# A change to a kernel

A Trainium2 kernel in Tile. Each change is traced through the code before it is run; then its result is given, and at the end why.

## The inputs

From the reference program:

~~~python
kernel_name = 'mk_decoder_preln_d2_seqx_r4_5f9f77'
~~~

The reference program's inputs, by name, type and shape:

~~~text
x: float32 [8, 112, 512]
ctx_2048: float32 [8, 375, 512]
mask_BxS2_ik0: int32 [8, 375]
mask_BxS2_bk0: bool [8, 375]
L0_attn_wq: float32 [512, 512]
L0_attn_bq: float32 [512]
L0_attn_wk: float32 [512, 512]
L0_attn_bk: float32 [512]
L0_attn_wv: float32 [512, 512]
L0_attn_bv: float32 [512]
L0_attn_wo: float32 [512, 512]
L0_attn_bo: float32 [512]
L0_xattn_Wq: float32 [512, 512]
L0_xattn_bq: float32 [512]
L0_xattn_Wk: float32 [512, 512]
L0_xattn_bk: float32 [512]
L0_xattn_Wv: float32 [512, 512]
L0_xattn_bv: float32 [512]
L0_xattn_Wo: float32 [512, 512]
L0_xattn_bo: float32 [512]
L0_xattn_ln_gamma: float32 [512]
L0_xattn_ln_beta: float32 [512]
L0_xattn_residual_scale: float32 []
L0_ffn_ln1_w: float32 [512]
L0_ffn_ln2_w: float32 [512]
L0_ffn_Wq: float32 [512, 4096]
L0_ffn_Wk: float32 [512, 512]
L0_ffn_Wv: float32 [512, 512]
L0_ffn_Wo: float32 [4096, 512]
L0_ffn_Wr: float32 [512, 32]
L0_ffn_expert_bias: float32 [32]
L0_ffn_Wg: float32 [32, 512, 256]
L0_ffn_Wu: float32 [32, 512, 256]
L0_ffn_Wd: float32 [32, 256, 512]
L0_ffn_Wsg: float32 [512, 256]
L0_ffn_Wsu: float32 [512, 256]
L0_ffn_Wsd: float32 [256, 512]
L1_attn_Wq: float32 [512, 512]
L1_attn_Wk: float32 [512, 512]
L1_attn_Wv: float32 [512, 512]
L1_attn_Wo: float32 [512, 512]
L1_attn_learnable_bias: float32 [32, 256]
L1_attn_softmax_offset: float32 [32]
L1_xattn_norm_w: float32 [512]
L1_xattn_wq: float32 [512, 512]
L1_xattn_wk: float32 [512, 512]
L1_xattn_wv: float32 [512, 512]
L1_xattn_wo: float32 [512, 512]
L1_xattn_wg: float32 [512, 512]
L1_ffn_w_gate: float32 [2048, 512]
L1_ffn_w_up: float32 [2048, 512]
L1_ffn_w_down: float32 [512, 2048]
~~~

## The kernel

This version passes the check below. Parts that the changes do not touch are left out, as marked.

~~~python
from contextlib import ExitStack, contextmanager
from functools import partial
from itertools import chain
import numpy as np
import concourse.bass as bass
import concourse.tile as tile
from concourse import mybir
from concourse._compat import with_exitstack
from concourse.masks import make_causal_mask, make_identity
FP = mybir.dt.float32
BF = mybir.dt.bfloat16
U8 = mybir.dt.uint8
# ... lines 13 to 17 left out
P = 128
B, S, D = 8, 112, 512
S2 = 375
NT = B * S
NTT = NT // P
HALF = NT // 2
HB = B // 2
KC = D // P
NKC = 3
KEYS = S2 // NKC
TAIL = 96
EARLY = S2 - TAIL
NEXP, NI, TOPK = 32, 256, 8
NBLK_MIN = NT * TOPK // P
NBLK = (NT * TOPK - NEXP) // P + NEXP
NWB = 6
NROWS = 4
SLOTS_MIN = 66
SLOTS = -(-NBLK // NWB) * NWB
# ... lines 37 to 40 left out
def decoder(ctx: ExitStack, tc: tile.TileContext, a, out: bass.AP):
# ... lines 42 to 58 left out
    V, A, G, T = (Engine(e) for e in (nc.vector, nc.scalar, nc.gpsimd, nc.tensor))
# ... lines 60 to 68 left out
    sm = ctx.enter_context(tc.tile_pool(name="sm", bufs=3))
    rowp = ctx.enter_context(tc.tile_pool(name="rowp", bufs=3))
    work = [None]
    ps = ctx.enter_context(tc.tile_pool(name="ps", bufs=2, space=PSUM))
    @contextmanager
    def phase(name, waits="pool"):
        with tc.tile_pool(name=name, bufs=1, reuse_waits=waits) as stay, tc.tile_pool(
            name=f"{name}w", bufs=2, reuse_waits=waits
        ) as w:
            work[0] = w
            yield stay
    bank = [ps.tile([P, 512], FP, tag=f"bank{i}", name=f"bank{i}", bufs=1) for i in range(8)]
    turns = {"mm": 0, "sc": 0, "tp": 0}
    def turn(what):
        turns[what] += 1
        return turns[what] % 2
# ... lines 85 to 97 left out
    def four_heads(lhs, rhs, m, n):
        for c in range(KC):
            for j in range(4):
                rows = slice(32 * j, 32 * j + 32)
# ... lines 102 to 153 left out
    def row_scales(src, root=rsqrt, terms=(ONCE,)):
# ... lines 155 to 160 left out
    def normed(dst, src, mvr, scale=None):
        V.tensor_scalar(dst, src, mvr[:, 0:1], mvr[:, 2:3] if scale is None else scale,
                        ALU.subtract, ALU.mult)
    def transpose_tile(hT, src, t, weight=None):
# ... lines 165 to 187 left out
        pp = mm_ps()
# ... lines 189 to 194 left out
    def project_T_all(dst, hT, w, bias=None):
# ... lines 196 to 210 left out
    def value_tile(rows, nh, dh, tag, chunks=1):
# ... lines 212 to 247 left out
        pp = mm_ps()
        matmul_k(pp, lambda k: hT[:, k, t * P : (t + 1) * P], lambda k: w[:, k, :], n)
        return pp
    def self_values(hT, w, b, va, nh, dh, bias=None):
        pp = mm_ps()
        matmul_k(pp[:S, :], lambda k: hT[:, k, b * S : (b + 1) * S], lambda k: w[:, k, :])
        src = pp[:S, :].rearrange("p (h e) -> p h e", e=dh)
# ... lines 255 to 260 left out
    def normed_exps(scores, scale, less, n):
        probs = []
# ... lines 263 to 293 left out
    def all_of(pieces):
        while True:
            try:
                next(pieces)
            except StopIteration as end:
                return end.value
    def l0_self_attention():
        wq, wk_, wv, wo = (load_w(a[n], n) for n in ("a0_wq", "a0_wk", "a0_wv", "a0_wo"))
        with phase("a0") as p0:
# ... lines 303 to 308 left out
            qT = p0.tile([P, KC, NT], FP, tag="qT", name="qT")
            kT = p0.tile([P, KC, NT], FP, tag="kT", name="kT")
            oT = p0.tile([P, KC, NT], FP, tag="oT", name="oT")
            def project(half):
                for dst, w, bias in ((qT, wq, bq0), (kT, wk_, bk0)):
                    for c in range(KC):
                        pp = project_T(hT, w, c, half)
                        A.activation(dst[:, c, half * HALF : (half + 1) * HALF], pp, AF.Identity,
                                     bias=bias[:, c : c + 1])
# ... lines 318 to 337 left out
            for b in range(B):
                tok = slice(b * S, (b + 1) * S)
                scores = four_heads(lambda c: qT[:, c, tok], lambda c: kT[:, c, tok], S, S)
                probs = normed_exps(scores, 32.0**-0.5, lambda j: causal4, S)
                va = values(b)
                next(beside)
                if waiting is not None:
                    averages_of(oT, *waiting)
                    finished[0] = b
                next(beside)
                waiting = b, va, probs
            averages_of(oT, *waiting)
# ... lines 350 to 388 left out
    def any_early():
        with tc.tile_pool(name="early", bufs=1) as tmp:
            return counted_early(tmp)
    def counted_early(tmp):
# ... lines 393 to 401 left out
        rows = tmp.tile([KEYS, 1], FP, tag="emr", name="emr")
# ... lines 403 to 405 left out
        pp = sc_ps()
# ... lines 407 to 437 left out
    def l0_cross_attention(early, y):
        wq, wk_, wv, wo = (load_w(a[n], n) for n in ("c0_wq", "c0_wk", "c0_wv", "c0_wo"))
        with phase("c0") as p0:
            qT = p0.tile([P, KC, NT], FP, tag="qT", name="qT")
# ... lines 442 to 471 left out
            oT = p0.tile([P, KC, NT], FP, tag="oT", name="oT")
            project_T_all(qT, hT, wq, bq1)
            hT = new_hT()
            def project_out(t, bank, root):
                pp = bank()
                matmul_k(pp, lambda k: oT[:, k, t * P : (t + 1) * P], lambda k: wo[:, k, :])
                d = work[0].tile([P, D], FP, tag="d", name="d")
# ... lines 479 to 489 left out
            LATE = 4
            def queries_by_head(b):
                qbd = work[0].tile([P, KC, 4, S], FP, tag="kbd", name="qbd", bufs=1)
                for c in range(KC):
                    block_diagonal(qbd[:, c], qT[:, c, b * S : (b + 1) * S], mask4, 4)
# ... lines 495 to 502 left out
            def finish(b, po):
                turn_outputs(oT, b, outputs(po), tp_ps())
            def from_last_keys(stay):
# ... lines 506 to 511 left out
                V.tensor_scalar_mul(bvs[TAIL:, :], bvs[TAIL:, :], float(EARLY))
# ... lines 513 to 518 left out
                for pT in pTs:
                    A.activation(pT[TAIL:].rearrange("p c q -> p (c q)"), far[TAIL:, :], AF.Exp)
                vas = [stay.tile([TAIL + 1, 16, 33], FP, tag=f"vat{i}", name=f"vat{i}")
                       for i in range(2)]
                for va in vas:
                    G.memset(va[:TAIL, :, 32:33], 1.0)
                    G.memset(va[TAIL:, :, 32:33], float(EARLY))
# ... lines 526 to 535 left out
                def average(b, va):
                    for j in range(4):
                        pT = pTs[4 * (b % 2) + j]
                        for c in range(KC):
                            h = 4 * c + j
                            T.matmul(po[h // 8][:S, h % 8 * 33 : h % 8 * 33 + 33], pT[:, c, :],
# ... lines 542 to 544 left out
                tiles = [early_tile(t) for t in range(LATE)]
                def go_on(t):
                    if 0 <= t < LATE:
                        next(tiles[t], None)
                with in_order():
                    for b in range(B):
                        scores = four_heads(lambda c: kT[:, c, b, :],
                                            lambda c: qT[:, c, b * S : (b + 1) * S], TAIL, S)
                        for j, sc in enumerate(scores):
                            pT = pTs[4 * (b % 2) + j][:TAIL]
                            V.tensor_scalar(pT, sc, -lim, lim, ALU.max, ALU.min)
                            A.activation(pT, pT, AF.Exp, bias=mbias[:, b : b + 1],
                                         scale=mscale[:, b : b + 1])
                        go_on(b - 5)
                        va = values(b)
                        if turning is not None:
                            turn_outputs(oT, *turning, tp_ps())
# ... lines 562 to 564 left out
                        if waiting is not None:
# ... lines 566 to 568 left out
                    turn_outputs(oT, *turning, tp_ps())
                    turning = average(*waiting)
                    go_on(LATE - 1)
                    go_on(LATE - 1)
                    turn_outputs(oT, *turning, tp_ps())
            def from_all_keys():
                mbias, mscale = mask_terms(a["c0_mask"], KEYS, B * NKC, "ma")
                for b in range(B):
# ... lines 577 to 581 left out
                    for c in range(KC):
                        pT = work[0].tile([KEYS, NKC, 4, S], FP, tag="pTx", name="pTx", bufs=1)
                        for kc in range(NKC):
                            i = b * NKC + kc
                            sc = sc_ps()
                            T.matmul(
# ... lines 588 to 592 left out
                            A.activation(e, e, AF.Exp, bias=mbias[:, i : i + 1],
                                         scale=mscale[:, i : i + 1])
                        if pending is not None:
# ... lines 596 to 599 left out
                for t in range(LATE):
# ... lines 601 to 603 left out
            late = [(all_of(project_out(t, mm_ps, rsqrt)), t) for t in range(LATE, NTT)]
        return hT, late
    def by_early(early, name, last_keys, all_keys):
        n = nc.values_load(early[0:1, 0:1], min_val=0, max_val=B * S2)
        outer = work[0]
        with tc.If(n < 1) as no_early:
            with tc.tile_pool(name=f"{name}s", bufs=1) as stay, tc.tile_pool(name=f"{name}t", bufs=2) as w:
                work[0] = w
                last_keys(stay)
        with no_early.Else():
            with tc.tile_pool(name=f"{name}a", bufs=2) as w:
                work[0] = w
                all_keys()
        work[0] = outer
    far_keys = tc.dram_tile([P, KC, B, TAIL], FP, name="far_keys")
    far_values = tc.dram_tile([TAIL, B, D], FP, name="far_values")
    def last_contexts(pool, half):
        cT = pool.tile([P, HB, KC, TAIL], FP, tag=f"cTk{half}", name=f"cTk{half}")
        for i in range(HB):
            nc.sync.dma_start(cT[:, i], a["ctxT"][half * HB + i][:, :, EARLY:])
# ... lines 624 to 636 left out
        pp = tp_ps()
# ... lines 638 to 643 left out
    def block_norm(y, t, root):
# ... lines 645 to 650 left out
        A.activation(y[t], x[t], AF.Identity, bias=shift, scale=mvr[:, 2:3])
        return xn
    def l0_block(yp, y, hT, late):
        weights = tc.dram_tile([NEXP * P, 3 * KC * NI], FP, name="weights")
        accs = [tc.dram_tile([NT + P, D], FP, name=f"acc{i}") for i in range(2)]
# ... lines 656 to 659 left out
    def rope_halves(dst, pp):
        src = pp.rearrange("p (b q) -> p b q", q=S)
        d = dst.rearrange("p (b q) -> p b q", q=S)
        V.tensor_tensor(d, src, cos0.unsqueeze(1).to_broadcast([P, HB, S]), ALU.mult)
        qs = work[0].tile([P, HB, S], FP, tag="qs", name="qs")
# ... lines 665 to 670 left out
    def l0_block_attention(y, hT, late, weights, prepare):
        wk_, wv = load_w(a["f0_wk"], "f0_wk"), load_w(a["f0_wv"], "f0_wv")
        with phase("f0", "tile") as p0:
            kT = p0.tile([P, 4, NT], FP, tag="kT", name="kT")
            def new_queries(hg):
                qT = p0.tile([P, 4, NT], FP, tag="qT", name="qT", bufs=2)
                return qT, load_w(a["f0_wq"][hg], "f0_wq")
            def project_queries(qT, wq, i):
                half, j = i // 4, i % 4
                rope_halves(qT[:, j, half * HALF : (half + 1) * HALF], project_T(hT, wq, j, half))
            qT, wq = new_queries(0)
            v = p0.tile([S, B, D], FP, tag="v", name="v")
            for half in range(2):
                for g in range(4):
                    rope_halves(kT[:, g, half * HALF : (half + 1) * HALF], project_T(hT, wk_, g, half))
                for j in range(4):
                    project_queries(qT, wq, 4 * half + j)
# ... lines 688 to 694 left out
            def probabilities(hg, qT, b):
                sc = sc_ps()
                tok = slice(b * S, (b + 1) * S)
                for j in range(4):
                    T.matmul(
                        sc[:S, j * S : (j + 1) * S], qT[:, j, tok], kT[:, hg // 2, tok],
                        start=True, stop=True,
                    )
                s = work[0].tile([S, 4, S], FP, tag="s", name="s", bufs=4)
# ... lines 704 to 717 left out
            def average(hg, oT, b, s):
# ... lines 719 to 721 left out
                T.matmul(
# ... lines 723 to 725 left out
                A.copy(
                    oT[:, :, b * S : (b + 1) * S], po[:, : 4 * S].rearrange("p (j q) -> p j q", j=4)
                )
            def project_out(oT, wo, t):
                V.tensor_tensor(y[t], y[t], project_rows(oT, wo, t), ALU.add)
            halves = [a[n].rearrange("e p k n -> (e p) (k n)") for n in ("e0_wg", "e0_wu", "e0_wd")]
            def gather_weights(step, s):
                r = slice(step * P // 2, (step + 1) * P // 2)
                nc.sync.dma_start(weights[step * P // 2 : step * P // 2 + 1, :: KC * NI], s[:1, 0, :3])
                for i, src in enumerate(halves):
                    nc.sync.dma_start(weights[r, i * KC * NI : (i + 1) * KC * NI], src[r, :])
            waiting, finished = [], []
            for hg in range(8):
                wo = load_w(a["f0_wo"][hg], "f0_wo")
                oT = p0.tile([P, 4, NT], FP, tag="oT", name="oT", bufs=2)
# ... lines 741 to 744 left out
                for b in range(B):
                    waiting.append((hg, oT, b, probabilities(hg, qT, b)))
# ... lines 747 to 751 left out
                    if b < NTT:
                        finished.append((oT, wo, b))
                    if len(finished) > LAG:
                        project_out(*finished.pop(0))
                qT = qT_next
# ... lines 757 to 760 left out
    def rmsnorm_rows_T(hT, rows, src, weight):
        for t in range(NTT):
            sq = sc_ps()
            c = sm.tile([P, 2], FP, tag="rms", name="rms", bufs=8)
            A.activation(sq, src[t], AF.Square, scale=D**-0.5, accum_out=c[:, 0:1])
# ... lines 766 to 768 left out
            nc.sync.dma_start(rows[t * P : (t + 1) * P, :D], xn)
            transpose_tile(hT, xn, t, weight)
    def expert_constants(pool, accs):
# ... lines 772 to 775 left out
        wgus = wp.tile([P, 2, KC, NI], FP, tag="w", name="wgus")
# ... lines 777 to 779 left out
        nc.sync.dma_start(wds, a["e0_wsd"])
        zero = normed_rows()
        G.memset(zero, 0.0)
        for acc in accs:
            nc.sync.dma_start(acc[NT:, :], zero)
# ... lines 785 to 790 stand in the diff
            wr, ebias, wgus, wds = constants
            def counted(name, rows, n, base, step, mult, dtype=FP, pool=None):
                c = (pool or sp).tile([rows, n], dtype, tag=name, name=name)
                G.iota(c, pattern=[[step, n]], base=base, channel_multiplier=mult,
                       allow_small_or_imprecise_dtypes=True)
# ... lines 796 to 798 left out
            G.iota(buffer, pattern=[[0, SLOTS // NWB], [1, NWB]], base=0, channel_multiplier=0,
                   allow_small_or_imprecise_dtypes=True)
            turn = sp.tile([P, SLOTS], FP, tag="turn", name="turn")
            G.iota(turn, pattern=[[1, SLOTS // NWB], [0, NWB]], base=0, channel_multiplier=0,
                   allow_small_or_imprecise_dtypes=True)
            steps = counted("steps", P, (SLOTS - SLOTS_MIN) // NWB, SLOTS_MIN, NWB, 0)
# ... lines 805 to 807 left out
            spare = counted("spare", P, 1, NT, 1, 1)
            ones = sp.tile([P, P], BF, tag="ones", name="ones")
            G.memset(ones, 1.0)
            before = sp.tile([P, P], BF, tag="before", name="before")
# ... lines 812 to 823 left out
                nc.sync.dma_start(accs[0][t * P : (t + 1) * P, :], y[t])
            lg = mm_ps()
            for t in range(NTT):
                matmul_k(lg[:, t * NEXP : (t + 1) * NEXP],
                         lambda k: hT[:, k, t * P : (t + 1) * P], lambda k: wr[:, k, :])
# ... lines 829 to 835 stand in the diff
                G.indirect_dma_start(
                    dst, None, table, bass.IndirectOffsetOnAxis(ap=index, axis=0),
                    bounds_check=bound, oob_is_err=False,
                )
            def load_rows(i):
                gather(rows[i % NROWS], hrows, row_in[:, i : i + 1])
            def load_weights(i):
                gather(wbuf[i % NWB].rearrange("p m n -> p (m n)"), weights, wrow[:, i : i + 1],
                       NEXP * P - 1)
            hs = sp.tile([P, 2, NT], FP, tag="hid", name="hid")
            rank, few = o_ps()
            names = rank
            def shared_matmuls():
                for ic in range(2):
                    for half in range(2):
# ... lines 851 to 853 left out
                        for m, pp in ((0, pg), (1, pu)):
                            for k in range(KC):
                                T.matmul(pp[:, :HALF], wgus[:, m, k, ns], hT[:, k, tok],
                                         start=(k == 0), stop=(k == KC - 1))
                                if m == 1 and k == KC - 1:
                                    products.append((hs[:, ic, tok], pg[:, :HALF], pu[:, :HALF]))
# ... lines 860 to 871 left out
            with in_order():
# ... lines 873 to 888 left out
                T.matmul(few[:NEXP, :1], earlier[:, NTT, :], ones[:, :1], start=True, stop=True)
                T.matmul(rank[:, : NTT * NEXP], before, chosen.rearrange("p t e -> p (t e)"),
                         start=True, stop=False)
                T.matmul(rank[:, : NTT * NEXP], ones,
# ... lines 893 to 903 left out
                T.matmul(few[:, :NEXP], nblks, before[:NEXP, :NEXP], start=True, stop=True)
                T.matmul(few[:NEXP, NEXP : NEXP + 1], upto, nblks[:, :1], start=True, stop=True)
                T.matmul(few[:, NEXP + 1 : NEXP + 2], nblks, ones[:NEXP, :1], start=True, stop=True)
# ... lines 907 to 910 left out
                longer = sm.tile([P, (SLOTS - SLOTS_MIN) // NWB], FP, tag="longer", name="longer")
# ... lines 912 to 914 left out
                V.tensor_scalar_add(quarter, quarter, float(SLOTS_MIN // NWB))
                block = sp.tile([P, SLOTS], FP, tag="block", name="block")
                V.scalar_tensor_tensor(block, buffer, quarter, turn, ALU.mult, ALU.add)
# ... lines 918 to 922 left out
                T.matmul(few[:, :SLOTS], ones[:NEXP, :], ended, start=True, stop=True)
# ... lines 924 to 936 left out
                same = sp.tile([P, SLOTS - NWB], FP, tag="same", name="same")
                V.tensor_tensor(same, owner[:, NWB:], owner[:, : SLOTS - NWB], ALU.is_equal)
                V.scalar_tensor_tensor(wrow[:, NWB:], same, float(NEXP * P), wrow[:, NWB:],
# ... lines 940 to 976 left out
                def add_names(t, atlow, athigh):
                    for k in range(TOPK):
                        T.matmul(names[:, :SLOTS], atlow[:, k, :], athigh[:, k, :],
# ... lines 980 to 1015 left out
                wbuf.append(act.tile([P, 3, KC * NI], FP, tag="hT", name="wbh"))
                for i in range(3, NWB - 1):
                    load_weights(i)
                for t in range(NTT):
                    o = work[0].tile([P, D], FP, tag="ob", name="os", bufs=3)
# ... lines 1021 to 1023 left out
            def turned(i):
                h = rows[i % NROWS]
                tp = tp_ps()
                for c in range(KC):
                    T.transpose(tp[:, c * P : (c + 1) * P], h[:, c * P : (c + 1) * P], ident)
                hbT = work[0].tile([P, KC, P], FP, tag="hbT", name="hbT", bufs=4)
# ... lines 1030 to 1034 left out
            def hidden(i, hbT):
                wgu = wbuf[i % NWB][:, :2].rearrange("p m (k n) -> p m k n", k=KC)
# ... lines 1037 to 1041 left out
                sg = work[0].tile([P, 2 * P], FP, tag="sg", name="sgb")
                A.activation(sg, gu[:, : 2 * P], AF.Silu)
                hid = work[0].tile([P, 2, P], FP, tag="hidb", name="hidb", bufs=3)
                V.tensor_tensor(hid.rearrange("p c q -> p (c q)"), sg, gu[:, 2 * P :], ALU.mult)
                pick = sm.tile([P, NEXP], FP, tag="pick", name="pick")
                V.scalar_tensor_tensor(pick, expert, owner[:, i : i + 1], rows[i % NROWS][:, D:],
# ... lines 1048 to 1051 left out
            def back(i, hid):
                wd = wbuf[i % NWB][:, 2].rearrange("p (k n) -> p k n", k=2)
                matmul_k(outs[i % 2], lambda k: hid[:, k, :], lambda k: wd[:, k, :], 2)
            def add_rows(i, w):
                o = work[0].tile([P, D], FP, tag="ob", name="ob", bufs=3)
                A.mul(o, outs[i % 2], w)
                G.indirect_dma_start(
                    accs[i % 2], bass.IndirectOffsetOnAxis(ap=row_out[:, i : i + 1], axis=0), o, None,
                    compute_op=ALU.add,
                )
            def run(lo, hi):
                ahead = [turned(i) for i in range(lo, min(lo + 2, hi))]
                previous = None
                for i in range(lo, hi):
                    now = hidden(*ahead.pop(0))
                    if i + 2 < hi:
                        ahead.append(turned(i + 2))
                    if previous is not None:
                        back(*previous[:2])
                    if i + NWB - 1 < hi:
                        load_weights(i + NWB - 1)
                    if i + NROWS < hi:
                        load_rows(i + NROWS)
                    if previous is not None:
# ... lines 1076 to 1086 left out
            def rest(lo):
                with tc.If(blocks > lo):
                    hi = lo + NWB
# ... lines 1090 to 1102 left out
            odd = yp.tile([P, NTT, D], FP, tag="y", name="odd")
            for t in range(NTT):
                nc.sync.dma_start(odd[:, t, :], accs[1][t * P : (t + 1) * P, :])
                V.tensor_tensor(x[t], x[t], odd[:, t, :], ALU.add)
            sort.close()
    def gated(dst, wg, wu, hT, halves=(0, 1)):
        for half in halves:
# ... lines 1110 to 1112 left out
            matmul_k(pu[:, :HALF], lambda k: wu[:, k, :], lambda k: hT[:, k, tok])
            sg = work[0].tile([P, HALF], FP, tag="sg", name="sg")
            A.activation(sg, pg[:, :HALF], AF.Silu)
            V.tensor_tensor(dst[:, tok], sg, pu[:, :HALF], ALU.mult)
    def l1_self_attention():
# ... lines 1118 to 1140 stand in the diff
                )
            off_in = p0.tile([S, 32], FP, tag="off_in", name="off_in")
            nc.sync.dma_start(off_in, a["a1_off"].partition_broadcast(S))
            off = p0.tile([S, 2, 4, KC], FP, tag="off", name="off")
            V.tensor_copy(off, off_in.rearrange("p (c j i) -> p i j c", c=KC, j=4))
# ... lines 1146 to 1148 left out
            V.tensor_reduce(parity, mask8.rearrange("p (j i) -> p i j", i=2), AX.X, ALU.add)
            vas = [[p0.tile([S, 16, 2, 16], FP, tag=f"va{n}{i}", name=f"va{n}{i}")
                    for i in range(2)] for n in range(2)]
            for va in vas:
                for i in range(2):
# ... lines 1154 to 1160 stand in the diff
                raw = work[0].tile([P, HALF], FP, tag="raw", name="raw")
                pp = bank()
                matmul_k(pp[:, :HALF], lambda k: w[:, k, c * P : (c + 1) * P],
                         lambda k: hT[:, k, half * HALF : (half + 1) * HALF])
                yield
                A.copy(raw, pp[:, :HALF])
                yield
                pr = bank()
                T.matmul(pr[:, :HALF], rot1, raw, start=True, stop=True)
                qc = work[0].tile([P, HB, S], FP, tag="qc", name="qc", bufs=1)
                G.tensor_tensor(
                    qc, raw.rearrange("p (b q) -> p b q", q=S),
# ... lines 1173 to 1175 left out
                qs = work[0].tile([P, HB, S], FP, tag="qs", name="qs", bufs=1)
# ... lines 1177 to 1184 left out
            def project_out(t):
                pp = one_mm_ps()
                matmul_k(pp, lambda k: oT[:, k, t * P : (t + 1) * P], lambda k: wo[:, k, :])
# ... lines 1188 to 1190 left out
            STEPS = 2 * B
            queries, scores, probs, minima, sinks, turned = {}, {}, {}, {}, {}, {}
            def mask_queries(n):
                b, i = divmod(n, 2)
                queries[n] = work[0].tile([P, KC, S], FP, tag=f"q{i}", name=f"q{i}", bufs=1)
                G.tensor_scalar(queries[n], qT[:, :, b * S : (b + 1) * S], parity[:, i : i + 1],
                                None, ALU.mult)
            def take_scores(n):
                b, q = n // 2, queries.pop(n)
                scores[n] = four_heads(lambda c: q[:, c, :],
                                       lambda c: kT[:, c, b * S : (b + 1) * S], S, S)
            def add_biases(n):
                probs[n] = []
                for j, sc in enumerate(scores.pop(n)):
                    s = work[0].tile([S, KC, S], FP, tag="st", name="st", bufs=11)
                    V.scalar_tensor_tensor(s, sc, -(16.0**-0.5), dist[:, 2 * j + n % 2 :: 8, :],
                                           ALU.mult, ALU.subtract)
                    probs[n].append(s)
            def find_minima(n):
                mn = sm.tile([S, 4, KC], FP, tag="mxs", name="mxs")
                for j, s in enumerate(probs[n]):
                    V.tensor_reduce(mn[:, j, :], s, AX.X, ALU.min)
                V.tensor_tensor(mn, mn, less_off[:, n % 2], ALU.min)
                sinks[n] = sm.tile([S, 4, KC], FP, tag="sink", name="sink")
                V.tensor_tensor(sinks[n], mn, off[:, n % 2], ALU.add)
                minima[n] = mn
            def step(pieces):
                if pieces is not None:
                    next(pieces, None)
            def exps(n, j):
                if not 0 <= n < STEPS:
                    return
                if j == 0:
                    A.activation(sinks[n], sinks[n], AF.Exp)
                s = probs[n][j]
                for c in range(KC):
                    A.activation(s[:, c, :], s[:, c, :], AF.Exp, bias=minima[n][:, j, c : c + 1],
                                 scale=-1.0)
            def divide(n):
                if not 0 <= n < STEPS:
                    return
                den = sm.tile([S, 4, KC], FP, tag="den", name="den")
                for j, s in enumerate(probs[n]):
# ... lines 1234 to 1237 left out
                for j, s in enumerate(probs[n]):
                    G.tensor_tensor(s, s, rec[:, j, :].unsqueeze(2).to_broadcast([S, KC, S]),
                                    ALU.mult)
            def turn_probs(n, j):
                if not 0 <= n < STEPS:
                    return
                tp, s = tp_ps(), probs[n][j]
                for c in range(KC):
                    T.transpose(tp[:S, c * S : (c + 1) * S], s[:, c, :], ident[:S, :S])
                pT = work[0].tile([S, KC, S], FP, tag="pT", name="pT", bufs=12)
                A.copy(pT, tp[:S, : 4 * S].rearrange("p (c q) -> p c q", c=KC))
                turned.setdefault(n // 2, []).append(pT)
# ... lines 1250 to 1259 left out
            def average(b):
                pTs, pv = turned.pop(b), tp_ps()
                for c in range(KC):
                    for i in range(2):
                        for j in range(4):
                            va = vas[b % 2][i][:, 4 * c + j].rearrange("p i e -> p (i e)")
                            T.matmul(pv[32 * j : 32 * j + 32, c * S : (c + 1) * S], va,
                                     pTs[4 * i + j][:, c, :], start=(i == 0), stop=(i == 1))
                yield
                A.copy(oT[:, :, b * S : (b + 1) * S],
                       pv[:, : KC * S].rearrange("p (c q) -> p c q", c=KC))
                yield
            chunks = [(dst, w, c) for dst, w in ((qT, wq), (kT, wk_)) for c in range(KC)]
# ... lines 1273 to 1287 left out
            with in_order():
                chunk = out = vals = far = None
                norms = [next_rows(t) for t in range(NTT)]
                take_scores(0)
                mask_queries(1)
                for n in range(STEPS + 4):
                    b, odd = divmod(n - 4, 2)
                    sums = average(b) if 0 <= b < B and not odd else None
# ... lines 1296 to 1309 stand in the diff
                        step(chunk)
                    step(out)
                    if n + 2 < STEPS:
                        mask_queries(n + 2)
                    done = [t for t in range(NTT) if b * S < (t + 1) * P <= (b + 1) * S]
                    out = project_out(done[0]) if done and odd and b >= 0 else None
                    step(out)
                    step(sums)
                    if n + 1 < STEPS:
                        take_scores(n + 1)
                    exps(n - 1, 2)
                    exps(n - 1, 3)
                    step(sums)
                    turn_probs(n - 2, 2)
                    chunk = project(*chunks[n + 1], 1, one_mm_ps) if n < 7 else None
                    step(chunk)
                    if n >= B and n < 2 * B:
                        cT = work[0].tile([P, KC, TAIL], FP, tag="cTv", name="cTv")
                        nc.sync.dma_start(cT, a["ctxT"][n - B][:, :, EARLY:])
                        far = last_values(n - B, cT, c1_wv)
                        step(far)
                        step(far)
                    turn_probs(n - 2, 3)
                    step(chunk)
                    if n < STEPS:
                        find_minima(n)
                    divide(n - 1)
                    for at, tiles in ((17, (0, 1, 2)), (18, (3, 4)), (19, (5,))):
                        for i in range(3):
                            for t in tiles:
                                if n == at + (i > 1):
                                    step(norms[t])
                step(out)
                for i in range(3):
                    for t in (5, 6):
                        step(norms[t])
        return next_hT[0]
    def l1_cross_attention(early, hT):
        wg, wq, wo = (load_w(a[n], n) for n in ("c1_wg", "c1_wq", "c1_wo"))
        with phase("c1", "tile") as p0:
# ... lines 1350 to 1352 left out
            qT = p0.tile([P, KC, NT], FP, tag="qT", name="qT")
# ... lines 1354 to 1361 left out
            oT = p0.tile([P, KC, NT], FP, tag="oT", name="oT")
            def queries(c, half):
                pp = mm_ps()
                matmul_k(pp[:, :HALF], lambda k: wq[:, k, c * P : (c + 1) * P],
                         lambda k: hT[:, k, half * HALF : (half + 1) * HALF])
                yield
                A.copy(qT[:, c, half * HALF : (half + 1) * HALF], pp[:, :HALF])
                yield
            def take_gate(t):
                pp = project_rows(hT, wg, t)
                yield
                A.activation(gate[t], pp, AF.Tanh, scale=0.5)
                yield
            def project_out(t):
                pp = project_rows(oT, wo, t)
                yield
                V.scalar_tensor_tensor(gate[t], gate[t], 1.0, pp, ALU.add, ALU.mult)
                V.scalar_tensor_tensor(x[t], gate[t], 0.5, x[t], ALU.mult, ALU.add)
                yield
            for c in range(KC):
                all_of(queries(c, 0))
            all_of(queries(0, 1))
            LATE = 5
            def mask_of(b, lo, tag):
                mbias = work[0].tile([P, S2 - lo], FP, tag=tag, name=tag, bufs=2 if lo else 1)
                V.tensor_copy(mbias, mask[:, b, lo:])
                some = sm.tile([P, 1], FP, tag="some", name="some")
                V.tensor_reduce(some, mbias, AX.X, ALU.max)
                V.tensor_scalar(mbias, mbias, -1.0, -NEG, ALU.add, ALU.mult)
                return mbias, some
            def finish(b, po, some):
# ... lines 1393 to 1396 left out
                attention_out(oT, b, po, 32, 16, rec)
            def from_last_keys(stay):
                masks, scores, probs, turned = {}, {}, {}, {}
                def take_scores(b):
                    scores[b] = four_heads(lambda c: qT[:, c, b * S : (b + 1) * S],
                                           lambda c: kT[:, c, b, :], S, TAIL)
                def find_minima(b):
                    less = masks[b][0][:S].unsqueeze(1).to_broadcast([S, KC, TAIL])
                    mn = sm.tile([S, 4, KC], FP, tag="mxs", name="mxs")
                    probs[b] = []
                    for sc in scores.pop(b):
                        s = work[0].tile([S, KC, TAIL], FP, tag="st", name="st", bufs=9)
                        V.scalar_tensor_tensor(s, sc, -(32.0**-0.5), less, ALU.mult, ALU.subtract)
                        probs[b].append(s)
# ... lines 1411 to 1422 stand in the diff
                        V.tensor_reduce(den[:, j, :], s, AX.X, ALU.add)
                    rec = sm.tile([S, 4, KC], FP, tag="rec4", name="rec4")
                    V.reciprocal(rec, den)
                    for j, s in enumerate(probs[b]):
                        G.tensor_tensor(s, s, rec[:, j, :].unsqueeze(2).to_broadcast([S, KC, TAIL]),
                                        ALU.mult)
                def turn(b, js):
                    for j in js if b >= 0 else ():
                        turned.setdefault(b, []).append(turned_probs(probs[b][j], TAIL))
                def average(b):
                    pv, pTs = tp_ps(), turned.pop(b)
                    for c in range(KC):
                        for j in range(4):
                            h = 4 * c + j
                            T.matmul(
                                pv[32 * j : 32 * j + 32, c * S : (c + 1) * S],
                                va[:, b, 32 * h : 32 * h + 32], pTs[j][:, c, :],
                                start=True, stop=True,
                            )
                    A.mul(oT[:, :, b * S : (b + 1) * S],
                          pv[:, : KC * S].rearrange("p (c q) -> p c q", c=KC), masks[b][1])
# ... lines 1444 to 1467 stand in the diff
                            other = queries(b + 1, 1)
                        elif b - 3 < LATE:
                            other = project_out(b - 3)
                        next(other, None)
                        if b < B:
                            divide(b)
            def from_all_keys():
                wk_, wv = load_w(a["c1_wk"], "c1_wk"), load_w(a["c1_wv"], "c1_wv")
                for c in range(1, KC):
                    all_of(queries(c, 1))
                for t in range(NTT):
                    all_of(take_gate(t))
                for b in range(B):
                    tok = slice(b * S, (b + 1) * S)
                    kT, cT = context_keys(b, wk_, None)
                    va = context_values(cT, wv, None)
                    mbias, some = mask_of(b, 0, "mbias")
                    po = o_ps()
                    def probabilities(c):
                        s = work[0].tile([S, 4, S2], FP, tag="sx", name="sx", bufs=1)
                        for j in range(4):
                            rows = slice(32 * j, 32 * j + 32)
                            sc = sc_ps()
                            T.matmul(
                                sc[:S, :S2], qT[rows, c, tok], kT[rows, c, :], start=True, stop=True
# ... lines 1493 to 1500 left out
                    def average(c, s):
                        pT = work[0].tile([KEYS, NKC, 4, S], FP, tag="pTx", name="pTx", bufs=1)
                        for kc in range(NKC):
                            tp = tp_ps()
                            for j in range(4):
                                T.transpose(
# ... lines 1507 to 1514 left out
                for t in range(LATE):
                    all_of(project_out(t))
            by_early(early, "c1", from_last_keys, from_all_keys)
            for t in range(LATE, NTT):
                all_of(project_out(t))
    def l1_feed_forward():
        with phase("f1") as p0:
            hT = new_hT()
            layernorm_T(hT)
            h = p0.tile([P, 16, NT], FP, tag="hid", name="hid")
# ... lines 1525 to 1538 left out
    with tc.tile_pool(name="y", bufs=1) as yp:
# ... lines 1540 to 1549 left out
def _cols(v):
    return v.reshape(KC, P).T
def _rope(exponents):
    inv = np.float32(1.0) / np.power(np.float32(10000.0), exponents)
    ang = np.arange(S, dtype=np.float32)[:, None] * inv[None, :]
    return np.cos(ang).astype(np.float32).T, np.sin(ang).astype(np.float32).T
# ... lines 1556 to 1570 left out
def _layout(i):
    a = {}
    a["x"] = i["x"].reshape(NT, D)
# ... lines 1574 to 1584 left out
    for n in ("wq", "wk", "wv", "wo"):
        a[f"a0_{n}"] = _pack(i[f"L0_attn_{n}"].T)
    a["a0_bv"], a["a0_bo"] = i["L0_attn_bv"].reshape(1, D), i["L0_attn_bo"].reshape(1, D)
    for n, src in (("wq", "Wq"), ("wk", "Wk"), ("wv", "Wv"), ("wo", "Wo")):
        a[f"c0_{n}"] = _pack(i[f"L0_xattn_{src}"].T)
        a[f"a1_{n}"] = _pack(i[f"L1_attn_{src}"].T)
# ... lines 1591 to 1594 left out
    a["c0_mask"] = i["mask_BxS2_ik0"].reshape(B * NKC, KEYS).T
# ... lines 1596 to 1601 left out
    for n, src in (("wg", "Wg"), ("wu", "Wu"), ("wd", "Wd")):
# ... lines 1603 to 1608 left out
    for n in ("wq", "wk", "wv", "wo", "wg"):
        a[f"c1_{n}"] = _pack(i[f"L1_xattn_{n}"].T)
    a["c1_mask"] = i["mask_BxS2_bk0"].reshape(1, B * S2)
    for n, src in (("wg", "w_gate"), ("wu", "w_up")):
        a[f"f1_{n}"] = np.stack([_pack(w.T) for w in np.split(i[f"L1_ffn_{src}"], 4, axis=0)])
    a["f1_wd"] = np.stack([_pack(w.T) for w in np.split(i["L1_ffn_w_down"], 4, axis=1)])
    return a
def kernel(**inputs):
# ... lines 1617 to 1625 left out
    out = nc.dram_tensor("out_0", (NT, D), FP, kind="ExternalOutput").ap()
# ... lines 1627 to 1630 left out
~~~

## The check

Each version is built for the chip and then run in the instruction-level simulator with its race detector on. The run must end, and the outputs must be finite and agree with the reference within bounds. A version can fail by a data race, a semaphore race, a deadlock, NaN or inf, wrong values, a read of memory that it has not written, or a refusal by the build. The simulator fills memory that was never written with NaN and refuses most reads of bytes that still belong to an earlier tile. Tile gives a tile its slot at its first write; tiles of one tag take their slots in the order in which the code first writes them, while other ready work may be reordered; a deadlock over slots is found when the kernel is built.

## Change 1, to the kernel above

~~~diff
--- before.py
+++ after.py
@@ -785,6 +785,7 @@
         return wr, ebias, wgus, wds
     def l0_block_experts(yp, y, weights, accs, constants):
         with phase("e0") as p0:
+            wbuf = [p0.tile([P, 3, KC * NI], FP, tag=f"wb{i}", name=f"wb{i}") for i in range(NWB - 2)]
             sort = ExitStack()
             sp = sort.enter_context(tc.tile_pool(name="sort", bufs=1))
             hrows = tc.dram_tile([NT, D + NEXP], FP, name="hrows")
@@ -829,7 +830,6 @@
             def per_token(name, dtype=FP):
                 return sp.tile([P, NTT, NEXP], dtype, tag=name, name=name)
             row_in = p0.tile([P, SLOTS], I32, tag="row_in", name="row_in")
-            wbuf = [p0.tile([P, 3, KC * NI], FP, tag=f"wb{i}", name=f"wb{i}") for i in range(NWB - 2)]
             wbuf.append(yp.tile([P, 3, KC * NI], FP, tag="y", name="wby"))
             rows = [p0.tile([P, D + NEXP], FP, tag=f"hrow{i}", name=f"hrow{i}") for i in range(NROWS)]
             def gather(dst, table, index, bound=None):
@@ -1118,23 +1118,27 @@
         wq, wk_, wv, wo, c1_wv = (
             load_w(a[n], n) for n in ("a1_wq", "a1_wk", "a1_wv", "a1_wo", "c1_wv")
         )
-        with phase("a1") as p0:
+        with phase("a1", "tile") as p0:
+            qT = p0.tile([P, KC, NT], FP, tag="qT", name="qT")
+            rows = p0.tile([S, 32, S], FP, tag="oT", name="rows")
+            dist = p0.tile([S, 32, S], FP, tag="dist", name="dist")
             flip = p0.tile([S, S], FP, tag="flip", name="flip")
             G.memset(flip, 0.0)
             G.affine_select(
                 out=flip, in_=flip, compare_op=ALU.not_equal, fill=1.0, base=1 - S,
                 pattern=[[1, S]], channel_multiplier=1,
             )
-            dist = p0.tile([S, 32, S], FP, tag="dist", name="dist")
             src = a["a1_bias"]
+            for i in range(4):
+                nc.sync.dma_start(
+                    rows[:, 8 * i : 8 * i + 8],
+                    bass.AP(src.tensor, src.offset + 8 * i * (2 * S - 1),
+                            [[1, S], [2 * S - 1, 8], [1, S]])
+                )
             for i in range(8):
-                rows = work[0].tile([P, 4, S], FP, tag="raw", name="rows")[:S]
-                nc.sync.dma_start(
-                    rows, bass.AP(src.tensor, src.offset + 4 * i * (2 * S - 1),
-                                  [[1, S], [2 * S - 1, 4], [1, S]])
-                )
                 pp = sc_ps()
-                T.matmul(pp[:S, : 4 * S], flip, rows.rearrange("p h k -> p (h k)"),
+                T.matmul(pp[:S, : 4 * S], flip,
+                         rows[:, 4 * i : 4 * i + 4, :].rearrange("p h k -> p (h k)"),
                          start=True, stop=True)
                 V.tensor_copy(
                     dist[:, 4 * i : 4 * i + 4, :].rearrange("p h k -> p (h k)"), pp[:S, : 4 * S]
@@ -1154,7 +1158,6 @@
                     G.memset(va[i][:, :, 1 - i, :], 0.0)
             hT = new_hT()
             layernorm_T(hT)
-            qT = p0.tile([P, KC, NT], FP, tag="qT", name="qT")
             kT = p0.tile([P, KC, NT], FP, tag="kT", name="kT")
             oT = p0.tile([P, KC, NT], FP, tag="oT", name="oT")
             def project(dst, w, c, half, bank=mm_ps):
@@ -1296,14 +1299,14 @@
                     if n < STEPS:
                         add_biases(n)
                         if not odd:
-                            step(vals)
                             vals = values(n // 2)
                         step(vals)
                     elif n == STEPS:
-                        step(vals)
                         next_hT[0] = new_hT()
                     exps(n - 1, 0)
                     exps(n - 1, 1)
+                    if odd and n < STEPS:
+                        step(vals)
                     turn_probs(n - 2, 0)
                     turn_probs(n - 2, 1)
                     for _ in range(3):
@@ -1411,12 +1414,10 @@
                     for j, s in enumerate(probs[b]):
                         V.tensor_reduce(mn[:, j, :], s, AX.X, ALU.min)
                     return mn
-                def exps(b, j, mn):
-                    if mn is not None:
-                        s = probs[b][j]
-                        for c in range(KC):
-                            A.activation(s[:, c, :], s[:, c, :], AF.Exp, bias=mn[:, j, c : c + 1],
-                                         scale=-1.0)
+                def exps(b, j):
+                    for c in range(KC) if b < B else ():
+                        s = probs[b][j][:, c, :]
+                        A.activation(s, s, AF.Exp, bias=minima[b][:, j, c : c + 1], scale=-1.0)
                 def divide(b):
                     den = sm.tile([S, 4, KC], FP, tag="den", name="den")
                     for j, s in enumerate(probs[b]):
@@ -1444,24 +1445,25 @@
                 masks[0] = mask_of(0, EARLY, "mbt")
                 with in_order():
                     take_scores(0)
+                    minima = [find_minima(0)]
                     other = iter(())
                     for b in range(B + 1):
                         gates = take_gate(b) if b < NTT else iter(())
+                        if b + 1 < B:
+                            take_scores(b + 1)
+                            masks[b + 1] = mask_of(b + 1, EARLY, "mbt")
                         next(gates, None)
-                        mn = find_minima(b) if b < B else None
+                        exps(b, 0)
+                        exps(b, 1)
+                        turn(b - 1, (0, 1))
+                        exps(b, 2)
+                        turn(b - 1, (2, 3))
+                        exps(b, 3)
+                        if b + 1 < B:
+                            minima.append(find_minima(b + 1))
                         next(other, None)
-                        if b + 1 < B:
-                            masks[b + 1] = mask_of(b + 1, EARLY, "mbt")
-                        exps(b, 0, mn)
-                        turn(b - 1, (0, 1))
-                        exps(b, 1, mn)
-                        turn(b - 1, (2, 3))
-                        exps(b, 2, mn)
-                        exps(b, 3, mn)
                         if b > 0:
                             average(b - 1)
-                        if b + 1 < B:
-                            take_scores(b + 1)
                         next(gates, None)
                         other = iter(())
                         if b < 3:
~~~

### Trace

1. Hunks in order.
   - Hunk 1 and 2: `wbuf = [p0.tile(... tag=f"wb{i}" ...)]` moves to the top of phase e0; same pool, tags and shapes.
   - Hunk 3: phase a1 takes `"tile"` waits; `qT` is declared first; `rows` becomes one [S, 32, S] tile under tag `oT`, filled by four DMAs; the flip matmuls read slices of it.
   - Hunk 4: the later `qT` line goes.
   - Hunk 5: the third `step(vals)` moves from the next even trip to the odd trip.
   - Hunk 6: c1's `exps` takes its minimum from a list `minima`.
   - Hunk 7: c1's loop calls `take_scores(b + 1)` at the top of trip b, and `find_minima(b + 1)` at the end of the exps. It touches the score banks, tags `st`, `mxs`, `mbt`, `some`, and reads of `qT`.

2. wbuf. Its first use is still in `load_weights`, and `wbuf.append(... tag="y" ...)` still follows the list, so indices 0 to 3 are the `wb` tiles and index 4 is `wby`. A slot is given at first write, so the earlier call takes nothing sooner. Closed by the unchanged `gather(wbuf[i % NWB]...)`.

3. `rows` under `oT`: is the size the same? 32 × 112 × 4 = 14336 bytes per partition; `oT` is 4 × 896 × 4 = 14336. With one slot, `oT` must wait for the last read of `rows`. The eight flip matmuls come before the loop; the first write of `oT` is `A.copy(oT...)` in `average(0)`, at n = 4. The first writes of the tag are in code order (rows, then oT), so no cycle arises.

4. The DMA geometry. For i = 0 the source offset is 0, with pattern [1,112], [223,8], [1,112], into `rows[:, 0:8]`. For i = 3 the offset is 24 × 223, into heads 24 to 31. The old form was offset 4·i·223 with four heads each, so head h sits at 223·h in both. Matmul i reads heads 4i to 4i+3, 448 columns of fp32, 1792 bytes, inside one 2 KiB bank, as the Trainium skill's PSUM page requires. All operands have 112 partitions starting at 0. `dist` is a plain SBUF destination for VectorE. Closed.

5. `qT` early and `"tile"` waits. `qT` is first written by `project`, as before. Phases f0 and c1 use the same mode; how the mode forms its waits is not printed, and nothing here bypasses Tile's tracking.

6. `step(vals)`. Old count per generator: even n, odd n, next even n, three steps. New: even n, odd n, and odd n again after `exps(n - 1, 1)`; three steps. At n = 0, `vals` is made and stepped; at n = 1 it is stepped twice. At n = 15 the last generator finishes, so the removed step at n == STEPS has nothing left to do. `odd` from `divmod(n - 4, 2)` has n's parity: n = 1 gives (-2, 1).

7. Does the third step overwrite `vas[b % 2]` before its reader? `average(b - 2)` is made at n = 2b and takes both steps in that trip; `values(b)` takes its second and third steps at n = 2b + 1. For b = 2: read at n = 4, write at n = 5. The reader `average(2)` runs at n = 8. The segments of `values` are left out, but any bank they read is now read sooner. No fault there.

8. c1's `exps`. `minima[b]` is appended in order: entry 0 before the loop, entry b + 1 in trip b. At b = 8 the iterable is `()`, so neither `probs[8]` nor `minima[8]` is touched. Closed by `for c in range(KC) if b < B else ()`.

9. Slots in the c1 loop. `st` has 9. `find_minima(b + 1)` comes after `turn(b - 1, (2, 3))`, so probs[b] and the four new ones are 8 live. `some` has 3: some(b + 1) is written in trip b, where some(b - 1) still serves `average(b - 1)`; the reused slot is that of some(b - 2), last read in trip b - 1. `mbt` has 2, and mbias(b - 1) was last read by `find_minima(b - 1)`, earlier. No deadlock.

10. Score banks. `find_minima(b)` reads scores[b] in trip b - 1 (or before the loop), and `take_scores(b + 1)` overwrites the banks at the top of trip b, so read precedes write. Between `take_scores(b + 1)` and `find_minima(b + 1)` there now lie the turns; which bank `turned_probs` takes is left out, so that part stays open.

11. Operands of the moved `take_scores(b + 1)`: is `qT` complete when it reads? It reads `qT[:, c, b * S : (b + 1) * S]` for c = 0 to 3. Before the loop, `all_of(queries(c, 0))` fills columns 0 to 447 for every c, and `all_of(queries(0, 1))` fills 448 to 895 for c = 0 only. The rest come from `other = queries(b + 1, 1)` under `if b < 3`.
   - A `queries` generator does its matmuls up to the first `yield`, and `A.copy(qT[:, c, half * HALF : ...], ...)` only on the second `next`.
   - Trip 0: `other = queries(1, 1)`, and the closing `next(other, None)` issues matmuls.
   - Trip 1: take_scores(2), columns 224 to 335, written. Then `next(other)` copies c = 1; `other = queries(2, 1)`.
   - Trip 2: take_scores(3), columns 336 to 447, written. Then c = 2 is copied; `other = queries(3, 1)` and only its matmuls are issued.
   - Trip 3: `take_scores(4)` is now first. It reads columns 448 to 559 for c = 0 to 3. For c = 3 the copy comes from `next(other, None)`, which stands after `exps(b, 3)` and `find_minima(b + 1)` of this same trip.

12. Does anything close it? In the old order trip 3 ran `next(other, None)` first and `take_scores(b + 1)` late, so the copy for c = 3 just made it. Now the matmul is traced ahead of the write. Tile orders conflicting accesses by the order traced, so the copy becomes a write after the read and cannot come first. No printed line writes `qT[:, 3, 448:896]` earlier; `from_all_keys` has its own queries in the other branch. Lines 1354 to 1361 are left out, but the pre-loop fills are printed and cover c = 0 alone. So the stationary operand for c = 3, batch 4, is bytes that this tile never wrote: leftover data of an earlier phase, or NaN.

13. Later trips: take_scores(5) in trip 4 follows the copy, so only batch 4, heads 12 to 15, is hit. No cycle results, as the copy merely waits for the matmul.

14. Weighing. The a1 and e0 changes close by count. The missing `qT` quarter is met on every schedule once the last-keys branch runs; whether the data takes that branch (`n < 1`) is not visible, though the change tunes exactly it. The simulator refuses such a read before any wrong value or NaN reaches an output. The forecast is a read of unwritten or foreign bytes at `take_scores(4)` in trip 3.

Verdict before the run: it reads memory that it has not written, or goes out of bounds (chance of passing: 4 in 100).

### Result

The version read memory that it had not written, or went out of bounds.

~~~text
RuntimeError: Attempt to read data for sbuf tensor qT_13485 (id: 1999) accessed memory that's potentially conflicting with
  - oT_11338 (line 1162, id: 1700)
~~~

## Trying a fix

Step 11 found this fault. The read of `qT_13485` is its c = 3 operand for batch 4; `oT_11338`, id 1700, line 1162, is phase a1's `oT`, whose bytes that quarter still holds. The repair must trace the copy of `queries(3, 1)` before `take_scores(4)`.

~~~diff
--- before.py
+++ after.py
@@ -1450,4 +1450,5 @@
                     for b in range(B + 1):
                         gates = take_gate(b) if b < NTT else iter(())
+                        next(other, None)
                         if b + 1 < B:
                             take_scores(b + 1)
@@ -1462,5 +1463,4 @@
                         if b + 1 < B:
                             minima.append(find_minima(b + 1))
-                        next(other, None)
                         if b > 0:
                             average(b - 1)
~~~

Trip 3 now copies `qT[:, 3, 448:896]` before `take_scores(4)`, and c = 1 and 2 are copied earlier still. The scores stay at the top of the trip. Each `other` still gets two steps; for `project_out` the second only reads its bank sooner, with `gate[t]` long written. No tile or bank is added. The bank of `turned_probs`, left out, remains the main risk, since a wrong value there would have been hidden by this stop. Chance of passing: 87 in 100.

The patched version passed the check.

The run confirms that, with `next(other, None)` ahead of the scores, `take_scores(4)` no longer reads unwritten bytes, and that the open bank of `turned_probs` brings no fault in the check; the patched version was not run on a chip. The patch cures the fault. The second step of `project_out` does more than read its bank: it also writes `gate[t]` and `x[t]`, and these writes come sooner too. The patch gives up the late place of the second step in all trips, though trip 3 alone needs it early. Filling one more chunk before the loop, with the later ones started a trip sooner, is another place to mend.

## Why change 1 failed

The rule is that a tile's bytes must be written through that tile before a matmul reads them, and it comes from the message and the code. Tile keeps conflicting accesses in traced order and cannot supply a write that is traced after its read. Before the change, `next(other, None)` preceded `take_scores(b + 1)` in each trip. A chip would be harmed (not run): the matmul is issued before the copy and would use old bytes as the queries of batch 4, heads 12 to 15.

The trace in hindsight. The forecast was right. Steps 11 and 12 decided it, and both hold: placing `A.copy` on the second `next` shows the late chunk, and the printed lines have no earlier writer.

Step 12 left "leftover data of an earlier phase, or NaN" open; the message names an earlier tile. Step 14's doubt about the branch is settled: `from_all_keys` completes `qT` before its loop, so the read came from the last-keys side. Steps 7 and 10 rested on left-out bodies (`values`, `turned_probs`); the patched version passed with those places as they were.

To carry over. When a consumer is moved earlier in a software-pipelined loop, recount for each trip which `next` of a generator performs the write it reads, and test the first trip whose slice crosses into the half that is filled lazily.
